# A change to a kernel

A Trainium2 kernel in raw Bass. Each change is traced through the code before it is run; then its result is given, and at the end why.

## The inputs

The reference program's inputs, by name, type and shape:

~~~text
x: float32 [64, 128, 256]
adj: float32 [64, 128, 128]
nodemask: float32 [64, 128]
L0_gnn_Wqk: float32 [256, 512]
L0_gnn_Wv: float32 [256, 256]
L0_ffn_W_gate: float32 [256, 8]
L0_ffn_b_gate: float32 [8]
L0_ffn_W_thr: float32 [256, 1]
L0_ffn_b_thr: float32 [1]
L0_ffn_W_exp: float32 [8, 256, 256]
L0_ffn_b_exp: float32 [8, 256]
L1_gnn_W1: float32 [256, 256]
L1_gnn_b1: float32 [256]
L1_gnn_W2: float32 [256, 256]
L1_gnn_b2: float32 [256]
L1_gnn_W3: float32 [256, 256]
L1_gnn_b3: float32 [256]
L1_ffn_expert_weights: float32 [2048, 2]
L1_ffn_expert_indices: int32 [2048, 2]
L1_ffn_w1: float32 [8, 256, 1024]
L1_ffn_w2: float32 [8, 1024, 256]
~~~

## The kernel

This version passes the check below. Parts that the changes do not touch are left out, as marked.

~~~python
from contextlib import ExitStack
import concourse.bass as bass
from concourse import mybir
ALU = mybir.AluOpType
ACT = mybir.ActivationFunctionType
AX = mybir.AxisListType
F32 = mybir.dt.float32
F32R = mybir.dt.float32r
I32 = mybir.dt.int32
P = 128
EPS = 1e-5
MAX_THRESHOLD = 0.25
ENGINES = 5
TINY = 1e-30
EXPERT_BANK = (3, 4, 5, 4)
SUPPORT_BANK = (1, 1, 6)
AGG_BANK = (7, 7, 6)
QUAD = 32
class Graph:
    def __init__(self, n, half, par, quarter=None, slot=None):
        self.n, self.half, self.par = n, half, par
        self.quarter, self.slot = (n // 4, n % 4) if isinstance(n, int) else (quarter, slot)
    def plus(self, k):
        total = self.par + k
        if self.slot is None:
            return Graph(self.n + k, self.half + total // 2, total % 2)
        of_four = self.slot + k
        return Graph(self.n + k, self.half + total // 2, total % 2, self.quarter + of_four // 4, of_four % 4)
def wait_from(eng, sem, value):
    if not (isinstance(value, int) and value <= 0):
        eng.wait_ge(sem, value)
def pairs_of_graphs(eng, body, first, last):
    with eng.Fori(first // 2, last // 2) as half:
        for par in range(2):
            body(Graph(half * 2 + par, half, par))
def second_pair(body):
    for n in (2, 3):
        body(Graph(n, 1, n - 2))
# ... lines 39 to 42 left out
def split_product(pe, out, lhs, rhs, first, last):
    (lhs_hi, lhs_lo), (rhs_hi, rhs_lo) = lhs, rhs
    pe.matmul(out, lhs_lo, rhs_hi, start=first, stop=False)
    pe.matmul(out, lhs_hi, rhs_lo, start=False, stop=False)
    return pe.matmul(out, lhs_hi, rhs_hi, start=False, stop=last)
def build(nc, x, adj, nodemask, Wqk, Wv, W_gate, b_gate, W_thr, b_thr, W_exp, b_exp,
          W1, b1, W2, b2, W3, b3, moe_weights, moe_indices, moe_w1, moe_w2, out):
    B, N, D = x.shape
    A = Wqk.shape[1] // 2
    E = W_gate.shape[1]
    ME, _, F = moe_w1.shape
    T, TOP = moe_indices.shape
    KD = D // P
    KF = F // P
# ... lines 57 to 69 stand in the diff
        def sb(name, shape, dt=F32, stack=ctx):
            return stack.enter_context(nc.sbuf_tensor(name, shape, dt))
        sems = {}
        def sem(name):
            if name not in sems:
                sems[name] = ctx.enter_context(nc.semaphore(name))
            return sems[name]
        bank = [ctx.enter_context(nc.psum_tensor(f"bank{i}", [P, 512], F32)) for i in range(8)]
# ... lines 78 to 81 left out
        wraw = sb("wraw", [P, 2 * KD * F])
# ... lines 83 to 85 left out
        NGATE = E + 2
# ... lines 87 to 100 left out
        p_all = sb("p_all", [P, B])
# ... lines 102 to 116 stand in the diff
        texp_i = sb("texp_i", [P, TILES], I32)
# ... lines 118 to 178 left out
        late = ExitStack()
# ... lines 180 to 187 stand in the diff
        my = [sb(f"my{i}", [P, HALVES * D], F32, late) for i in range(2)]
        fx = sb("fx", [P, D], F32, late)
        fy = [sb(f"fy{k}", [P, D], F32, late) for k in range(TOP)]
        fslot = sb("fslot", [P, TOP], I32, late)
        facc = sb("facc", [P, D], F32, late)
        fo = sb("fo", [P, D], F32, late)
        late.close()
        setup = ExitStack()
        qkv_raw = sb("qkv_raw", [P, KD * (2 * A + D)], F32, setup)
        qkT = sb("qkT", [P, 2 * KD * D], F32, setup)
        gnn_raw = sb("gnn_raw", [P, 3 * KD * D], F32, setup)
        mv_f = sb("mv_f", [P, KD * 2 * D], F32, setup)
# ... lines 200 to 207 stand in the diff
        graw = gate_raw[:, :].rearrange("p (k n) -> p k n", k=KD)
# ... lines 209 to 214 stand in the diff
                     for i in range(2)] for last, at in W2_AT.items()}
        gw3 = [t[:, 0:3 * QUAD].rearrange("p (r c) -> p r c", c=QUAD)[:, :, 0:E] for t in gw]
# ... lines 217 to 222 stand in the diff
        BEFORE = TT + 6
        COMBINE = BEFORE + 4
        assert COMBINE + 2 * TT <= B - 4 and COMBINE % 2 == 0
        block = ctx.enter_context(nc.Block())
# ... lines 227 to 241 stand in the diff
            eng.sem_inc(sem("passed"), 1)
        def norm_stats(dve, src, bufs, name, n, between=None):
            st, mean_var, _, _ = bufs
            step = sem(name + "_step")
            nc.vector.bn_stats(st[:, :], src).then_inc(step, 1)
            if between is not None:
                between()
            own_wait(dve, (step, n * 2 + 1))
            nc.vector.bn_aggr(mean_var[:, :], st[:, :]).then_inc(step, 1)
        def norm_rstd(pool, bufs, name, n):
            _, mean_var, veps, rs = bufs
            own_wait(pool, (sem(name + "_step"), n * 2 + 2))
            nc.gpsimd.tensor_scalar(veps[:, :], mean_var[:, 1:2], EPS, None, ALU.add).then_inc(
                sem(name + "_veps"), 1)
            pool.wait_ge(sem(name + "_veps"), n + 1)
            nc.gpsimd.tensor_tensor(rs[:, :], veps[:, :], minus_half[:, :], ALU.pow).then_inc(
                sem(name + "_rstd"), 1)
        def norm_apply(dve, src, dst, bufs, name, n):
            _, mean_var, _, rs = bufs
            dve.wait_ge(sem(name + "_rstd"), n + 1)
            nc.vector.tensor_scalar(dst, src, mean_var[:, 0:1], rs[:, 0:1], ALU.subtract, ALU.mult).then_inc(
                sem(name + "_normed"), 1)
        LNA, LNB = (stats, mv, veps, rstd), (statsb, mvb, vepsb, rstdb)
        LNM = tuple(zip(statsm, mvm, vepsm, rstdm))
        @block.sync
        def _(sp):
# ... lines 268 to 307 left out
            def stash(g):
                sp.wait_ge(sem("adjT_kept"), g.n + 1)
                sp.wait_ge(sem("v_kept"), g.n + 1)
                sp.dma_start(kept[bass.ds(g.n, 1)].rearrange("o p d -> (o p) d"), st[g.slot][:, :]).then_inc(
# ... lines 312 to 316 left out
            def load_and_zero(g):
                load_and_stash(g)
                if g.par == 0:
                    sp.dma_start(xg[bass.ds((g.half - 1) * SLOTS, SLOTS), :].rearrange("(h p) d -> p h d", p=P),
# ... lines 321 to 327 stand in the diff
            for n in range(B - 4, B):
# ... lines 329 to 332 left out
            def load2(g):
                wait_from(sp, sem("x1_ready"), g.n - 1)
                sp.dma_start(vin[g.par][:, :], kept[bass.ds(g.n, 1), :, 0:D].rearrange("o p d -> (o p) d")).then_inc(
                    sem(f"x_in{g.par}"), 16)
                sp.dma_start(xin[g.par][:, :], x[bass.ds(g.n, 1)].rearrange("o p d -> (o p) d")).then_inc(
# ... lines 338 to 342 left out
            def store(g):
                sp.wait_ge(sem("x3_ready"), g.n + 1)
                sp.dma_start(out[bass.ds(g.n, 1)].rearrange("o p d -> (o p) d"), xo[g.par][:, :]).then_inc(
                    sem(f"x3_out{g.par}"), 16)
            def step(g, load=True):
                if not isinstance(g.n, int) or g.n >= 3:
                    store(g.plus(-3))
                if load:
                    load2(g.plus(4))
# ... lines 352 to 377 stand in the diff
                    load_w1(g.n + 1)
# ... lines 379 to 383 left out
            def load_x3(t):
                wait_from(sp, sem("f1"), t)
                sp.dma_start(fx[:, :], out[bass.ds(t, 1)].rearrange("o p d -> (o p) d")).then_inc(sem("fx_in"), 16)
# ... lines 387 to 401 left out
            sp.wait_ge(sem("scattered"), 16 * TOP * TT)
# ... lines 403 to 405 left out
            step(Graph(BEFORE - 2, BEFORE // 2 - 1, 0))
# ... lines 407 to 413 stand in the diff
            step(Graph(BEFORE + 1, BEFORE // 2, 1))
            pairs_of_graphs(sp, step, BEFORE + 2, COMBINE)
# ... lines 416 to 435 left out
        def _(pool):
# ... lines 437 to 439 left out
            nc.gpsimd.memset(gad[:, E:E + 1], TINY).then_inc(sem("consts_set"), 1)
# ... lines 441 to 443 left out
            nc.gpsimd.affine_select(out=ident[:, :], in_=ident[:, :], compare_op=ALU.not_equal, fill=1.0,
                                    base=0, pattern=[[-1, P]], channel_multiplier=1).then_inc(sem("ident_set"), 1)
# ... lines 446 to 455 stand in the diff
                nc.gpsimd.memset(t[:, :], 0.0).then_inc(sem("rows_zeroed"), 1)
# ... lines 457 to 463 left out
            nc.gpsimd.tensor_tensor(gnn_lo[:, :], gnn_raw[:, :], gnn_hi[:, :].bitcast(F32),
                                    ALU.subtract).then_inc(sem("gnn_split"), 1)
# ... lines 466 to 499 left out
            def step(g, nx2=True, b1=True, b2=True, routed=None, rows=None, summed=None):
                if routed is not None:
                    slots_out(routed)
                if summed is not None:
                    slots_in(summed)
                if b1:
                    add_b3(g.plus(-1))
                if nx2:
                    attend(g.plus(2))
                if routed is not None:
                    scatter(routed, 0)
                if summed is not None:
                    gather(summed, 0)
                if b2:
                    split_agg(2, g.plus(-2))
                if nx2:
                    norm_rstd(pool, LNA, "c", g.n + 2)
                if rows is not None:
                    rstd_rows(rows)
                if routed is not None:
                    scatter(routed, 1)
                if summed is not None:
                    gather(summed, 1)
                if b1:
                    split_agg(1, g.plus(-1))
                norm_rstd(pool, LNB, "d", g.n)
# ... lines 526 to 533 left out
            def slots_in(t):
                own_wait(pool, (sem("fy_in"), t * (16 * TOP)), (sem("f2"), t))
                nc.gpsimd.tensor_copy(fslot[:, :], slot_i[:, bass.ds(t * TOP, TOP)]).then_inc(sem("gidx_ready"), 1)
            def gather(t, k):
                own_wait(pool, (sem("gidx_ready"), t + 1))
                nc.gpsimd.indirect_dma_start(
                    out=fy[k][:, :], out_offset=None, in_=yg[:, :],
                    in_offset=bass.IndirectOffsetOnAxis(ap=fslot[:, k:k + 1], axis=0)).then_inc(sem("fy_in"), 16)
# ... lines 542 to 556 stand in the diff
                    rstd_rows(g.n + 2)
            pool.wait_ge(sem("b3_in"), 16)
            attend(Graph(0, 0, 0))
            norm_rstd(pool, LNA, "c", 0)
            attend(Graph(1, 0, 1))
            norm_rstd(pool, LNA, "c", 1)
# ... lines 563 to 569 stand in the diff
            step(Graph(BEFORE - 3, BEFORE // 2 - 2, 1))
            step(Graph(BEFORE - 2, BEFORE // 2 - 1, 0), rows=0)
            step(Graph(BEFORE - 1, BEFORE // 2 - 1, 1))
# ... lines 573 to 579 stand in the diff
                g = Graph(half * 2, half, 0)
# ... lines 581 to 591 left out
        def _(act):
# ... lines 593 to 620 left out
            def second(g):
# ... lines 622 to 626 left out
            def both(g):
# ... lines 628 to 694 left out
            def step(g, nxt=True, nx2=True, b1=True, b2=True, rows=None):
                one, two = g.plus(-1), g.plus(-2)
                keep_gwT(g)
                if nx2:
                    scale_v(g.plus(2))
                if b2:
                    relu(1, two)
                if nxt:
                    hi_a(g.plus(1))
                if b1:
                    hi_agg(0, one, keep=False)
                keep_bias(g)
                if b2:
                    hi_agg(2, two)
                if nxt:
                    gate_exp(g.plus(1))
                if b1:
                    relu(0, one)
                if rows is not None:
                    high_rows(rows)
                if b1:
                    hi_agg(1, one)
            def prepare(j):
                high_rows(j)
                high_w1(j)
# ... lines 720 to 730 stand in the diff
                else:
                    wait_from(act, sem("layer2_done"), j)
                act.wait_ge(sem("w2_in"), (j + 1) * 16)
                for q in range(2):
                    at = W2_AT[last] + q * HW // 2
                    nc.scalar.copy(msplit[:, at:at + HW // 2],
                                   wraw[:, HW + q * HW // 2:HW + (q + 1) * HW // 2]).then_inc(sem("w2_hi"), 1)
            def gelu(g):
# ... lines 739 to 752 stand in the diff
                split_w2(g.n - 1)
                gelu(g)
# ... lines 755 to 769 left out
# ... lines 770 to 776 stand in the diff
            keep_y(Graph(TILES - 1, (TILES - 1) // 2, (TILES - 1) % 2))
            step(Graph(BEFORE + 1, BEFORE // 2, 1))
            pairs_of_graphs(act, step, BEFORE + 2, B - 2)
# ... lines 780 to 789 left out
        def _(dve):
# ... lines 791 to 796 left out
            count = 0
            def step_done(ins):
                nonlocal count
                ins.then_inc(sem("routed"), 1)
                count += 1
# ... lines 802 to 808 stand in the diff
            for e in range(ME):
                nc.vector.tensor_scalar(oh3[:, e, :], ri_f[:, :], float(e), None, ALU.is_equal).then_inc(
# ... lines 811 to 816 left out
            def running_sum(bufs, width):
                cur, shift = 0, 1
                while shift < width:
                    dve.wait_ge(sem("routed"), count)
                    src, dst = bufs[cur], bufs[1 - cur]
                    step_done(nc.vector.tensor_tensor(dst[..., shift:], src[..., shift:], src[..., :width - shift],
                                                      ALU.add))
                    step_done(nc.vector.tensor_copy(dst[..., :shift], src[..., :shift]))
                    cur, shift = 1 - cur, shift * 2
                dve.wait_ge(sem("routed"), count)
                return cur
            step_done(nc.vector.tensor_copy(scan[0][:, :], bank[1][:, 0:ME * NG]))
            cur = running_sum(sc3, NG)
            step_done(nc.vector.tensor_copy(counts[:, :], sc3[cur][:, :, NG - 1]))
# ... lines 831 to 861 stand in the diff
                                    ALU.subtract).then_inc(sem("mv_split"), 1)
            phase_end(dve, 1)
            def low_first(g):
                dve.wait_ge(sem("a_hi"), g.n + 1)
                wait_from(dve, sem("qv_done"), g.n - 1)
                nc.vector.tensor_tensor(xT_lo[g.par][:, :], bank[g.par][:, 0:D], xT_hi[g.par][:, :].bitcast(F32),
                                        ALU.subtract).then_inc(sem("a_split"), 1)
# ... lines 869 to 879 left out
            def both(g, ahead=2):
# ... lines 881 to 1047 left out
            def add_first(t):
# ... lines 1049 to 1051 left out
                nc.vector.scalar_tensor_tensor(out=facc[:, :], in0=fy[0][:, :], scalar=rw[:, bass.ds(t * TOP, 1)],
                                               in1=fx[:, :], op0=ALU.mult, op1=ALU.add).then_inc(sem("f1"), 1)
            def add_second(t):
                dve.wait_ge(sem("f1"), t + 1)
                wait_from(dve, sem("fo_out"), t * 16)
                nc.vector.scalar_tensor_tensor(out=fo[:, :], in0=fy[1][:, :], scalar=rw[:, bass.ds(t * TOP + 1, 1)],
                                               in1=facc[:, :], op0=ALU.mult, op1=ALU.add).then_inc(sem("f2"), 1)
            def norm_rows(j):
                rows_stats(j)
# ... lines 1061 to 1094 stand in the diff
                    norm_rows(g.n + 2)
# ... lines 1096 to 1118 left out
            low_rows(0)
# ... lines 1120 to 1126 stand in the diff
                g = Graph(half * 2, half, 0)
# ... lines 1128 to 1143 left out
        def _(pe):
# ... lines 1145 to 1154 left out
            for c in range(2):
                for a in range(KD):
                    for k in range(KD):
                        src = qkv_raw[:, k * 2 * A + c * A + a * P:k * 2 * A + c * A + (a + 1) * P]
                        last = nc.tensor.transpose(bank[3 + c][:, a * D + k * P:a * D + (k + 1) * P], src,
# ... lines 1160 to 1162 left out
            for k in range(KD):
                for a in range(KD):
                    last = nc.tensor.matmul(bank[5][:, k * D:(k + 1) * D],
# ... lines 1166 to 1182 left out
            def products(g):
# ... lines 1184 to 1189 left out
                for k in range(KD):
                    s = slice(k * P, (k + 1) * P)
                    last = split_product(nc.tensor, bank[4 + g.par][:, :],
# ... lines 1193 to 1195 left out
            def both(g):
# ... lines 1197 to 1214 left out
            def gate(g):
# ... lines 1216 to 1222 left out
                for k in range(1, KD):
                    last = nc.tensor.matmul(bank[2][:, 0:2 * NGATE], xT_hi[g.par][:, k * P:(k + 1) * P],
# ... lines 1225 to 1227 left out
            def experts(g, c, k):
# ... lines 1229 to 1232 left out
                last = split_product(nc.tensor, bank[EXPERT_BANK[c]][:, :], (xT_hi[g.par][:, s], xT_lo[g.par][:, s]),
# ... lines 1234 to 1244 left out
            def aggregate(l, g):
# ... lines 1246 to 1256 left out
                for c in range(KD):
                    last = nc.tensor.matmul(bank[AGG_BANK[l]][:, c * P:(c + 1) * P], src[:, c * P:(c + 1) * P],
                                            adjTs[g.par][:, :], start=True, stop=True)
                last.then_inc(sem(f"agg{l}_done"), 1)
            def support(l, g):
# ... lines 1262 to 1268 left out
                to = bank[SUPPORT_BANK[l]][:, 0:D]
# ... lines 1270 to 1272 left out
                for k in range(KD):
                    s = slice(k * P, (k + 1) * P)
                    last = split_product(nc.tensor, to, (aT_hi[l][:, s], aT_lo[l][:, s]),
                                         (gnh[:, l, k, :], gnl[:, l, k, :]), l == 2 and k == 0, k == KD - 1)
                last.then_inc(sem(f"sup{l}_done"), 1)
            def step(g, nxt=True, b1=True, b2=True, rows=None, begin=False):
# ... lines 1279 to 1307 left out
                    experts(new, 0, 0)
# ... lines 1309 to 1344 stand in the diff
                last.then_inc(sem("layer2_done"), 1)
            def tile_step(g):
                layer1(g.n)
# ... lines 1348 to 1363 left out
            pe.wait_ge(sem("gwT_split"), BEFORE)
# ... lines 1365 to 1371 stand in the diff
            step(Graph(BEFORE, BEFORE // 2, 0), begin=True)
            pe.wait_ge(sem("hid0_ready"), BEFORE)
            layer2(Graph(TILES - 1, (TILES - 1) // 2, (TILES - 1) % 2))
            pe.wait_ge(sem("y_ready"), TILES)
# ... lines 1376 to 1408 left out
~~~

## The check

Each version is built for the chip and then run in the instruction-level simulator with its race detector on. The run must end, and the outputs must be finite and agree with the reference within bounds. A version can fail by a data race, a semaphore race, a deadlock, NaN or inf, wrong values, a read of memory that it has not written, or a refusal by the build. The simulator fills memory that was never written with NaN and refuses most reads of bytes that still belong to an earlier tile.

## Change 1, to the kernel above

~~~diff
--- before.py
+++ after.py
@@ -57,13 +57,17 @@
     TT = T // P
     SLOTS = 256
     HALVES = SLOTS // P
-    TILES = (T * TOP + ME * (SLOTS - 1)) // SLOTS
+    BLOCKS = (T * TOP + ME * (P - 1)) // P
+    WIDE = 16
+    NARROW = BLOCKS - WIDE * HALVES
+    TILES = WIDE + NARROW
+    ZEROED = 21
     NG = TT * TOP
     MAXT = T * TOP // SLOTS
     INV = 1.0 / float(A) ** 0.5
-    assert TILES * HALVES % 4 == 2 and B % 4 == 0 and N == P and D == A == 2 * P and E == ME == 8
-    xg = nc.dram_tensor("routed_x", [TILES * SLOTS, D], F32)
-    yg = nc.dram_tensor("routed_y", [TILES * SLOTS, D], F32)
+    assert WIDE == T * TOP // SLOTS and WIDE == 2 * (NARROW + 1) and BLOCKS * P <= ZEROED * SLOTS and B % 4 == 0 and N == P and D == A == 2 * P and E == ME == 8
+    xg = nc.dram_tensor("routed_x", [ZEROED * SLOTS, D], F32)
+    yg = nc.dram_tensor("routed_y", [ZEROED * SLOTS, D], F32)
     kept = nc.dram_tensor("kept", [B, P, D + P], F32)
     ctx = ExitStack()
     with ctx:
@@ -102,15 +106,19 @@
         ri_i = sb("ri_i", [P, NG], I32)
         rw = sb("rw", [P, NG])
         ri_f = sb("ri_f", [P, NG])
-        ends = [sb(f"ends{i}", [P, ME]) for i in range(2)]
+        ends = [sb(f"ends{i}", [P, 2 * ME]) for i in range(2)]
         counts = sb("counts", [P, ME])
-        first_slot = sb("first_slot", [P, ME])
-        ntiles = sb("ntiles", [P, ME])
-        base = sb("base", [P, ME])
-        steps_i = sb("steps_i", [P, MAXT], I32)
-        steps_f = sb("steps_f", [P, MAXT])
-        tiles_i = sb("tiles_i", [P, TILES], I32)
-        tiles_f = sb("tiles_f", [P, TILES])
+        steps_i = sb("steps_i", [P, 2 * MAXT], I32)
+        steps_f = sb("steps_f", [P, 2 * MAXT])
+        tiles_i = sb("tiles_i", [P, 2 * (TILES + 1)], I32)
+        tiles_f = sb("tiles_f", [P, 2 * (TILES + 1)])
+        of_kind = sb("of_kind", [P, 2 * ME])
+        bases = sb("bases", [P, 2 * ME])
+        spare = sb("spare", [P, 4])
+        past = sb("past", [P, ME])
+        offsets = sb("offsets", [P, 3 * ME])
+        wide_tile = sb("wide_tile", [P, TILES])
+        owner = sb("owner", [P, 2 * TILES])
         slot_f = sb("slot_f", [P, NG])
         slot_i = sb("slot_i", [P, NG], I32)
         texp_f = sb("texp_f", [P, TILES])
@@ -180,8 +188,7 @@
         msplit = sb("msplit", [P, 4 * KD * F], F32R, late)
         mx = sb("mx", [P, HALVES * D], F32, late)
         mxn = sb("mxn", [P, HALVES * D], F32, late)
-        mT_hi = sb("mT_hi", [P, KD * SLOTS], F32R, late)
-        mT_lo = sb("mT_lo", [P, KD * SLOTS], F32R, late)
+        mT = sb("mT", [P, 2 * KD * SLOTS], F32R, late)
         hf = [sb(f"hf{i}", [P, 512], F32, late) for i in range(KF // 2)]
         h_hi = [sb(f"h_hi{i}", [P, KF * SLOTS], F32R, late) for i in range(2)]
         h_lo = [sb(f"h_lo{i}", [P, KF * SLOTS], F32R, late) for i in range(2)]
@@ -200,8 +207,8 @@
         onehot = sb("onehot", [P, ME * NG], F32, setup)
         scan = [sb(f"scan{i}", [P, ME * NG], F32, setup) for i in range(2)]
         ranks = sb("ranks", [P, ME * NG], F32, setup)
-        cmp_n = sb("cmp_n", [P, ME * MAXT], F32, setup)
-        cmp_t = sb("cmp_t", [P, TILES * ME], F32, setup)
+        cmp_n = sb("cmp_n", [P, 2 * ME * MAXT], F32, setup)
+        cmp_t = sb("cmp_t", [P, 2 * TILES * ME], F32, setup)
         setup.close()
         mvh, mvl = (t[:, :].rearrange("p (k n) -> p k n", k=KD) for t in (mv_hi, mv_lo))
         gnh, gnl = (t[:, :].rearrange("p (l k n) -> p l k n", l=3, k=KD) for t in (gnn_hi, gnn_lo))
@@ -209,6 +216,7 @@
         gsplit = gate_split[:, :].rearrange("p (k t n) -> p k t n", k=KD, t=2)
         HW = KD * F
         exh, exl = (wsplit[:, i * 2 * HW:(i + 1) * 2 * HW].rearrange("p (k n) -> p k n", k=KD) for i in range(2))
+        w1raw = wraw[:, 0:HW].rearrange("p (k n) -> p k n", k=KD)
         m1h, m1l = (msplit[:, i * HW:(i + 1) * HW].rearrange("p (k n) -> p k n", k=KD) for i in range(2))
         W2_AT = {True: 0, False: 2 * HW}
         m2 = {last: [msplit[:, at + i * HW:at + (i + 1) * HW].rearrange("p (k n) -> p k n", k=KF)
@@ -217,6 +225,13 @@
         oh3 = onehot[:, :].rearrange("p (e g) -> p e g", e=ME)
         sc3 = [s[:, :].rearrange("p (e g) -> p e g", e=ME) for s in scan]
         rk3 = ranks[:, :].rearrange("p (e g) -> p e g", e=ME)
+        end3 = [t[:, :].rearrange("p (c e) -> p c e", c=2) for t in ends]
+        kind3, base3 = (t[:, :].rearrange("p (c e) -> p c e", c=2) for t in (of_kind, bases))
+        off3 = offsets[:, :].rearrange("p (c e) -> p c e", c=3)
+        own3 = owner[:, :].rearrange("p (c t) -> p c t", c=2)
+        index3 = tiles_f[:, :].rearrange("p (c t) -> p c t", c=2)[:, :, 0:TILES]
+        mT_hi, mT_lo = mT[:, 0:KD * SLOTS], mT[:, KD * SLOTS:2 * KD * SLOTS]
+        mT4 = mT[:, 0:KD * SLOTS].rearrange("p (k t n) -> p k t n", k=KD, t=2)
         PENULT, LAST = Graph(B - 2, B // 2 - 1, 0), Graph(B - 1, B // 2 - 1, 1)
         CHUNKS = 2 * HW // D
         HIGH_FROM, LOW_FROM = 8, 10
@@ -227,15 +242,24 @@
         def phase_end(eng, k):
             eng.drain().then_inc(sem("phase_done"), 1)
             eng.wait_ge(sem("phase_done"), ENGINES * k)
-        def steps_of_tiles(eng, step):
-            last_pair = (TILES - 2) // 2 * 2
-            step(Graph(1, 0, 1))
-            second_pair(step)
-            pairs_of_graphs(eng, step, 4, last_pair)
-            for n in range(last_pair, TILES):
+        ORDER = []
+        for n in range(NARROW):
+            ORDER += [2 * n, 2 * n + 1, WIDE + n]
+        ORDER += [WIDE - 2, WIDE - 1]
+        def halves(j):
+            return HALVES if ORDER[j] < WIDE else 1
+        def uses(j, h):
+            return sum(1 for i in range(j) if halves(i) > h)
+        def narrow(j):
+            return sum(1 for i in range(j) if halves(i) == 1)
+        def rows_of(j):
+            at = ORDER[j] * SLOTS if halves(j) == HALVES else WIDE * SLOTS + (ORDER[j] - WIDE) * P
+            return slice(at, at + halves(j) * P)
+        def steps_of_tiles(step):
+            for n in range(1, TILES):
                 step(Graph(n, n // 2, n % 2))
         def has_next(g, ahead):
-            return not isinstance(g.n, int) or g.n + ahead < TILES
+            return g.n + ahead < TILES
         def own_wait(eng, *waits):
             for s, v in waits:
                 wait_from(eng, s, v)
@@ -321,7 +345,7 @@
                                  zeros[:, :].unsqueeze(1).broadcast_to([P, HALVES, D])).then_inc(
                         sem("slots_zeroed"), 16)
             sp.wait_ge(sem("consts_set"), 3)
-            zeroed_by = 2 + TILES * HALVES
+            zeroed_by = 2 + 2 * ZEROED
             second_pair(load_and_zero)
             fours_of_graphs(sp, load_and_zero, 4, zeroed_by)
             fours_of_graphs(sp, load_and_stash, zeroed_by, B)
@@ -352,26 +376,25 @@
                 load_adj(g)
             def load_rows(j):
                 for h in range(HALVES):
-                    wait_from(sp, sem(f"m{h}_normed"), j)
-                sp.dma_start(mx[:, :].rearrange("p (h d) -> p h d", h=HALVES),
-                             xg[bass.ds(j * SLOTS, SLOTS), :].rearrange("(h p) d -> p h d", p=P)).then_inc(
-                    sem("rows_in"), 16)
+                    wait_from(sp, sem(f"m{h}_normed"), uses(j, h))
+                sp.dma_start(mx[:, 0:halves(j) * D].rearrange("p (h d) -> p h d", d=D),
+                             xg[rows_of(j), :].rearrange("(h p) d -> p h d", p=P)).then_inc(sem("rows_in"), 16)
             def load_w1(j):
-                e = sp.value_load(texp_i[0:1, bass.ds(j, 1)], min_val=0, max_val=ME - 1)
+                e = sp.value_load(texp_i[0:1, ORDER[j]:ORDER[j] + 1], min_val=0, max_val=ME - 1)
                 wait_from(sp, sem("w1_split"), j * KD)
                 sp.dma_start(wraw[:, 0:HW].rearrange("p (k n) -> p k n", k=KD),
                              moe_w1[bass.ds(e, 1)].rearrange("o (k p) n -> p (o k) n", p=P)).then_inc(
                     sem("w1_in"), 16)
             def load_w2(j):
-                e = sp.value_load(texp_i[0:1, bass.ds(j, 1)], min_val=0, max_val=ME - 1)
-                wait_from(sp, sem("w2_split"), j)
+                e = sp.value_load(texp_i[0:1, ORDER[j]:ORDER[j] + 1], min_val=0, max_val=ME - 1)
+                wait_from(sp, sem("w2_split"), j * 2)
                 sp.dma_start(wraw[:, HW:2 * HW].rearrange("p (k n) -> p k n", k=KF),
                              moe_w2[bass.ds(e, 1)].rearrange("o (k p) n -> p (o k) n", p=P)).then_inc(
                     sem("w2_in"), 16)
             def store_tile(g):
                 sp.wait_ge(sem("y_ready"), g.n + 1)
-                sp.dma_start(yg[bass.ds(g.n * SLOTS, SLOTS), :].rearrange("(h p) d -> p h d", p=P),
-                             my[g.par][:, :].rearrange("p (h d) -> p h d", h=HALVES)).then_inc(
+                sp.dma_start(yg[rows_of(g.n), :].rearrange("(h p) d -> p h d", p=P),
+                             my[g.par][:, 0:halves(g.n) * D].rearrange("p (h d) -> p h d", d=D)).then_inc(
                     sem(f"y_out{g.par}"), 16)
             def tile_step(g):
                 if has_next(g, 1):
@@ -407,7 +430,7 @@
             load_rows(1)
             step(Graph(BEFORE - 1, BEFORE // 2 - 1, 1))
             load_rows(2)
-            steps_of_tiles(sp, tile_step)
+            steps_of_tiles(tile_step)
             store_tile(Graph(TILES - 2, (TILES - 2) // 2, (TILES - 2) % 2))
             step(Graph(BEFORE, BEFORE // 2, 0))
             store_tile(Graph(TILES - 1, (TILES - 1) // 2, (TILES - 1) % 2))
@@ -446,10 +469,15 @@
             pool.wait_ge(sem("consts_set"), 5)
             nc.gpsimd.affine_select(out=below[:, :], in_=ones[:, :], compare_op=ALU.is_gt, fill=0.0,
                                     base=0, pattern=[[1, P]], channel_multiplier=-1).then_inc(sem("below_set"), 1)
-            nc.gpsimd.iota(steps_i[:, :], pattern=[[SLOTS, MAXT]], base=0, channel_multiplier=0).then_inc(
+            nc.gpsimd.iota(steps_i[:, :], pattern=[[P, 2], [SLOTS, MAXT]], base=0, channel_multiplier=0).then_inc(
                 sem("iotas_set"), 1)
-            nc.gpsimd.iota(tiles_i[:, :], pattern=[[1, TILES]], base=0, channel_multiplier=0).then_inc(
-                sem("iotas_set"), 1)
+            nc.gpsimd.iota(tiles_i[:, 0:TILES + 1], pattern=[[1, TILES + 1]], base=-WIDE,
+                           channel_multiplier=0).then_inc(sem("iotas_set"), 1)
+            second = TILES + 1
+            nc.gpsimd.iota(tiles_i[:, second:second + WIDE], pattern=[[1, WIDE]], base=0,
+                           channel_multiplier=0).then_inc(sem("iotas_set"), 1)
+            nc.gpsimd.iota(tiles_i[:, second + WIDE:2 * second], pattern=[[1, (NARROW + 1) // 2], [0, 2]], base=WIDE,
+                           channel_multiplier=0).then_inc(sem("iotas_set"), 1)
             pool.wait_ge(sem("consts_set"), 2)
             norm_rstd(pool, LNA, "a", 0)
             for t in gw:
@@ -542,15 +570,16 @@
             def step_and_scatter(g):
                 step(g, routed=g.plus(-3))
             def rstd_rows(j):
-                for h in range(HALVES):
-                    norm_rstd(pool, LNM[h], f"m{h}", j)
+                for h in range(halves(j)):
+                    norm_rstd(pool, LNM[h], f"m{h}", uses(j, h))
             def split_h(g):
                 wait_from(pool, sem("layer2_done"), g.n - 1)
+                width = 2 * halves(g.n) * P
                 for q in range(KF // 2):
                     pool.wait_ge(sem("gelu"), g.n * (KF // 2) + (q + 1))
-                    nc.gpsimd.tensor_tensor(h_lo[g.par][:, q * 512:(q + 1) * 512], hf[q][:, :],
-                                            h_hi[g.par][:, q * 512:(q + 1) * 512].bitcast(F32),
-                                            ALU.subtract).then_inc(sem("h_split"), 1)
+                    s = slice(q * width, (q + 1) * width)
+                    nc.gpsimd.tensor_tensor(h_lo[g.par][:, s], hf[q][:, 512 - width:512],
+                                            h_hi[g.par][:, s].bitcast(F32), ALU.subtract).then_inc(sem("h_split"), 1)
             def tile_step(g):
                 split_h(g)
                 if has_next(g, 2):
@@ -563,7 +592,7 @@
             step(Graph(0, 0, 0), b1=False, b2=False)
             step(Graph(1, 0, 1), b2=False)
             step(Graph(2, 1, 0))
-            pool.wait_ge(sem("slots_zeroed"), 16 * TILES)
+            pool.wait_ge(sem("slots_zeroed"), 16 * ZEROED)
             step_and_scatter(Graph(3, 1, 1))
             pairs_of_graphs(pool, step_and_scatter, 4, BEFORE - 4)
             step_and_scatter(Graph(BEFORE - 4, BEFORE // 2 - 2, 0))
@@ -573,7 +602,7 @@
             rstd_rows(1)
             split_h(Graph(0, 0, 0))
             rstd_rows(2)
-            steps_of_tiles(pool, tile_step)
+            steps_of_tiles(tile_step)
             pairs_of_graphs(pool, step, BEFORE, COMBINE)
             own_wait(pool, (sem("y_out0"), 16 * ((TILES + 1) // 2)), (sem("y_out1"), 16 * (TILES // 2)))
             def pair_and_sum(half):
@@ -720,11 +749,16 @@
             def high_rows(j):
                 act.wait_ge(sem("m_turned"), j + 1)
                 wait_from(act, sem("layer1_done"), 4 * j)
-                nc.scalar.copy(mT_hi[:, :], bank[0][:, :]).then_inc(sem("m_hi"), 1)
+                if halves(j) == HALVES:
+                    nc.scalar.copy(mT_hi, bank[0][:, :]).then_inc(sem("m_hi"), 1)
+                else:
+                    nc.scalar.copy(mT4[:, :, 0, :], bank[0][:, 0:D].rearrange("p (k n) -> p k n", k=KD)).then_inc(
+                        sem("m_hi"), 1)
             def high_w1(j):
                 act.wait_ge(sem("w1_in"), (j + 1) * 16)
-                for k in range(KD):
-                    nc.scalar.copy(m1h[:, k, :], wraw[:, k * F:(k + 1) * F]).then_inc(sem("w1_hi"), 1)
+                for c in range(2):
+                    f = slice(c * F // 2, (c + 1) * F // 2)
+                    nc.scalar.copy(m1h[:, :, f], w1raw[:, :, f]).then_inc(sem("w1_hi"), 1)
             def split_w2(j, last=False):
                 if last:
                     act.wait_ge(sem("layer1_done"), 4 * TILES)
@@ -739,14 +773,20 @@
                 j = g.n
                 wait_from(act, sem("layer2_done"), j - 1)
                 for q in range(KF // 2):
-                    act.wait_ge(sem("layer1_done"), j * 4 + (q + 1))
-                    wait_from(act, sem("h_split"), (j - 1) * 4 + (q + 1))
-                    nc.scalar.activation(h_hi[g.par][:, q * 512:(q + 1) * 512], bank[2 + q][:, :], ACT.Gelu)
-                    nc.scalar.activation(hf[q][:, :], bank[2 + q][:, :], ACT.Gelu).then_inc(sem("gelu"), 1)
+                    if halves(j) == HALVES:
+                        act.wait_ge(sem("layer1_done"), j * 4 + (q + 1))
+                        wait_from(act, sem("h_split"), (j - 1) * 4 + (q + 1))
+                        nc.scalar.activation(h_hi[g.par][:, q * 512:(q + 1) * 512], bank[2 + q][:, :], ACT.Gelu)
+                        nc.scalar.activation(hf[q][:, :], bank[2 + q][:, :], ACT.Gelu).then_inc(sem("gelu"), 1)
+                    else:
+                        act.wait_ge(sem("h_summed"), narrow(j) * 4 + (q + 1))
+                        nc.scalar.activation(h_hi[g.par][:, q * 256:(q + 1) * 256], hf[q][:, 0:256], ACT.Gelu)
+                        nc.scalar.activation(hf[q][:, 256:512], hf[q][:, 0:256], ACT.Gelu).then_inc(sem("gelu"), 1)
             def keep_y(g):
                 act.wait_ge(sem("layer2_done"), g.n + 1)
                 wait_from(act, sem(f"y_out{g.par}"), g.half * 16)
-                nc.scalar.copy(my[g.par][:, :], bank[1][:, :]).then_inc(sem("y_ready"), 1)
+                width = halves(g.n) * D
+                nc.scalar.copy(my[g.par][:, 0:width], bank[1][:, 0:width]).then_inc(sem("y_ready"), 1)
             def tile_step(g):
                 if not (isinstance(g.n, int) and g.n == 1):
                     keep_y(g.plus(-2))
@@ -770,7 +810,7 @@
             step(Graph(BEFORE - 1, BEFORE // 2 - 1, 1), rows=0)
             gelu(Graph(0, 0, 0))
             prepare(1)
-            steps_of_tiles(act, tile_step)
+            steps_of_tiles(tile_step)
             split_w2(TILES - 1, last=True)
             keep_y(Graph(TILES - 2, (TILES - 2) // 2, (TILES - 2) % 2))
             step(Graph(BEFORE, BEFORE // 2, 0))
@@ -802,7 +842,7 @@
                 return count
             dve.wait_ge(sem("route_in"), 16)
             indices = step_done(nc.vector.tensor_copy(ri_f[:, :], ri_i[:, :]))
-            dve.wait_ge(sem("iotas_set"), 2)
+            dve.wait_ge(sem("iotas_set"), 4)
             step_done(nc.vector.tensor_copy(steps_f[:, :], steps_i[:, :]))
             iotas = step_done(nc.vector.tensor_copy(tiles_f[:, :], tiles_i[:, :]))
             dve.wait_ge(sem("routed"), indices)
@@ -831,31 +871,56 @@
             dve.wait_ge(sem("routed"), step_done(nc.vector.tensor_tensor(
                 ranks[:, :], scan[cur][:, :], bank[1][:, 0:ME * NG], ALU.subtract)))
             step_done(nc.vector.tensor_tensor(ranks[:, :], ranks[:, :], bank[1][:, ME * NG:2 * ME * NG], ALU.add))
-            dve.wait_ge(sem("routed"), step_done(nc.vector.tensor_tensor(
-                cmp_n[:, :].rearrange("p (e m) -> p e m", e=ME),
-                counts[:, :].unsqueeze(2).broadcast_to([P, ME, MAXT]),
-                steps_f[:, :].unsqueeze(1).broadcast_to([P, ME, MAXT]), ALU.is_gt)))
-            dve.wait_ge(sem("routed"), step_done(nc.vector.tensor_reduce(
-                ntiles[:, :], cmp_n[:, :].rearrange("p (e m) -> p e m", e=ME), AX.X, ALU.add)))
-            step_done(nc.vector.tensor_copy(ends[0][:, :], ntiles[:, :]))
-            cur = running_sum([t[:, :] for t in ends], ME)
-            step_done(nc.vector.tensor_tensor(base[:, :], ends[cur][:, :], ntiles[:, :], ALU.subtract))
-            dve.wait_ge(sem("routed"), step_done(nc.vector.tensor_tensor(
-                cmp_t[:, :].rearrange("p (t e) -> p t e", e=ME),
-                tiles_f[:, :].unsqueeze(2).broadcast_to([P, TILES, ME]),
-                ends[cur][:, :].unsqueeze(1).broadcast_to([P, TILES, ME]), ALU.is_ge)))
-            dve.wait_ge(sem("routed"), step_done(nc.vector.tensor_reduce(
-                texp_f[:, :], cmp_t[:, :].rearrange("p (t e) -> p t e", e=ME), AX.X, ALU.add)))
+            def then_wait(ins):
+                dve.wait_ge(sem("routed"), step_done(ins))
+            then_wait(nc.vector.tensor_tensor(
+                cmp_n[:, :].rearrange("p (c e m) -> p c e m", c=2, e=ME),
+                counts[:, :].unsqueeze(1).unsqueeze(3).broadcast_to([P, 2, ME, MAXT]),
+                steps_f[:, :].rearrange("p (c m) -> p c m", c=2).unsqueeze(2).broadcast_to([P, 2, ME, MAXT]), ALU.is_gt))
+            then_wait(nc.vector.tensor_reduce(
+                of_kind[:, :], cmp_n[:, :].rearrange("p (e m) -> p e m", m=MAXT), AX.X, ALU.add))
+            pairs, singles = kind3[:, 1, :], kind3[:, 0, :]
+            then_wait(nc.vector.tensor_tensor(singles, singles, pairs, ALU.subtract))
+            step_done(nc.vector.tensor_copy(ends[0][:, :], of_kind[:, :]))
+            cur = running_sum(end3, ME)
+            wide_in_all = end3[cur][:, 1, ME - 1:ME]
+            minus_free, excess, shift = spare[:, 0:1], spare[:, 1:2], spare[:, 2:3]
+            step_done(nc.vector.tensor_tensor(bases[:, :], ends[cur][:, :], of_kind[:, :], ALU.subtract))
+            step_done(nc.vector.tensor_scalar(minus_free, wide_in_all, float(WIDE), float(WIDE), ALU.min, ALU.subtract))
+            step_done(nc.vector.tensor_scalar(excess, wide_in_all, float(WIDE), float(WIDE), ALU.max, ALU.subtract))
+            then_wait(nc.vector.tensor_scalar(wide_tile[:, :], index3[:, 1, :], wide_in_all, None, ALU.is_lt))
+            step_done(nc.vector.scalar_tensor_tensor(out=shift, in0=excess, scalar=-2.0, in1=minus_free, op0=ALU.mult,
+                                                     op1=ALU.subtract))
+            step_done(nc.vector.tensor_scalar(past[:, :], base3[:, 0, :], minus_free, 0.0, ALU.add, ALU.max))
+            step_done(nc.vector.scalar_tensor_tensor(out=off3[:, 0, :], in0=base3[:, 0, :], scalar=wide_in_all, in1=pairs,
+                                                     op0=ALU.add, op1=ALU.subtract))
+            step_done(nc.vector.tensor_copy(off3[:, 1, :], base3[:, 1, :]))
+            step_done(nc.vector.tensor_copy(off3[:, 2, :], pairs))
+            then_wait(nc.vector.tensor_scalar(index3[:, 0, 0:WIDE], index3[:, 0, 0:WIDE], wide_in_all, float(WIDE),
+                                              ALU.subtract, ALU.add))
+            step_done(nc.vector.tensor_scalar(index3[:, 0, WIDE:TILES], index3[:, 0, WIDE:TILES], shift, None, ALU.add))
+            then_wait(nc.vector.scalar_tensor_tensor(out=off3[:, 0, :], in0=past[:, :], scalar=-0.5, in1=off3[:, 0, :],
+                                                     op0=ALU.mult, op1=ALU.add))
+            then_wait(nc.vector.tensor_tensor(off3[:, 0, :], off3[:, 0, :], off3[:, 1, :], ALU.subtract))
+            step_done(nc.vector.tensor_tensor(
+                cmp_t[:, :].rearrange("p (c t e) -> p c t e", c=2, e=ME),
+                index3.unsqueeze(3).broadcast_to([P, 2, TILES, ME]),
+                end3[cur].unsqueeze(2).broadcast_to([P, 2, TILES, ME]), ALU.is_ge))
+            then_wait(nc.vector.tensor_scalar(offsets[:, :], offsets[:, :], float(SLOTS), None, ALU.mult))
+            def for_all(k):
+                return off3[:, k, :].unsqueeze(2).broadcast_to([P, ME, NG])
+            step_done(nc.vector.tensor_reduce(owner[:, :], cmp_t[:, :].rearrange("p (t e) -> p t e", e=ME), AX.X, ALU.add))
+            then_wait(nc.vector.tensor_tensor(sc3[0], rk3, for_all(2), ALU.is_ge))
+            step_done(nc.vector.tensor_tensor(own3[:, 1, :], own3[:, 1, :], own3[:, 0, :], ALU.subtract))
+            then_wait(nc.vector.tensor_tensor(sc3[1], sc3[0], for_all(0), ALU.mult))
+            step_done(nc.vector.tensor_tensor(own3[:, 1, :], own3[:, 1, :], wide_tile[:, :], ALU.mult))
+            then_wait(nc.vector.tensor_tensor(sc3[0], sc3[1], for_all(1), ALU.add))
+            step_done(nc.vector.tensor_tensor(texp_f[:, :], own3[:, 1, :], own3[:, 0, :], ALU.add))
+            then_wait(nc.vector.tensor_tensor(sc3[1], sc3[0], rk3, ALU.add))
             step_done(nc.vector.tensor_scalar(texp_i[:, :], texp_f[:, :], float(ME - 1), None, ALU.min))
-            dve.wait_ge(sem("routed"), step_done(nc.vector.tensor_scalar(
-                first_slot[:, :], base[:, :], float(SLOTS), None, ALU.mult)))
-            for e in range(ME):
-                step_done(nc.vector.scalar_tensor_tensor(
-                    out=sc3[0][:, e, :], in0=rk3[:, e, :], scalar=first_slot[:, e:e + 1], in1=oh3[:, e, :],
-                    op0=ALU.add, op1=ALU.mult))
-            dve.wait_ge(sem("routed"), count)
-            dve.wait_ge(sem("routed"), step_done(nc.vector.tensor_reduce(
-                slot_f[:, :], scan[0][:, :].rearrange("p (e g) -> p g e", e=ME), AX.X, ALU.add)))
+            then_wait(nc.vector.tensor_tensor(sc3[0], sc3[1], oh3, ALU.mult))
+            then_wait(nc.vector.tensor_reduce(
+                slot_f[:, :], scan[0][:, :].rearrange("p (e g) -> p g e", e=ME), AX.X, ALU.add))
             step_done(nc.vector.tensor_copy(slot_i[:, :], slot_f[:, :]))
             dve.wait_ge(sem("mv_hi"), 1)
             nc.vector.tensor_tensor(mv_lo[:, :], mv_f[:, :], mv_hi[:, :].bitcast(F32),
@@ -1061,34 +1126,48 @@
                 rows_apply(j)
             def rows_stats(j):
                 dve.wait_ge(sem("rows_in"), (j + 1) * 16)
-                for h in range(HALVES):
-                    norm_stats(dve, mx[:, h * D:(h + 1) * D], LNM[h], f"m{h}", j)
+                for h in range(halves(j)):
+                    norm_stats(dve, mx[:, h * D:(h + 1) * D], LNM[h], f"m{h}", uses(j, h))
             def rows_apply(j):
                 wait_from(dve, sem("m_turned"), j)
-                for h in range(HALVES):
-                    norm_apply(dve, mx[:, h * D:(h + 1) * D], mxn[:, h * D:(h + 1) * D], LNM[h], f"m{h}", j)
+                for h in range(halves(j)):
+                    norm_apply(dve, mx[:, h * D:(h + 1) * D], mxn[:, h * D:(h + 1) * D], LNM[h], f"m{h}", uses(j, h))
             def prepare(j):
                 low_rows(j)
                 low_w1(j)
             def low_rows(j):
                 dve.wait_ge(sem("m_hi"), j + 1)
-                nc.vector.tensor_tensor(mT_lo[:, :], bank[0][:, :], mT_hi[:, :].bitcast(F32),
-                                        ALU.subtract).then_inc(sem("m_split"), 1)
-            def low_w1(j, parts=range(KD)):
-                for k in parts:
-                    dve.wait_ge(sem("w1_hi"), j * 2 + (k + 1))
-                    nc.vector.tensor_tensor(m1l[:, k, :], wraw[:, k * F:(k + 1) * F],
-                                            m1h[:, k, :].bitcast(F32), ALU.subtract).then_inc(sem("w1_split"), 1)
+                if halves(j) == HALVES:
+                    low = nc.vector.tensor_tensor(mT_lo, bank[0][:, :], mT_hi.bitcast(F32), ALU.subtract)
+                else:
+                    low = nc.vector.tensor_tensor(mT4[:, :, 1, :], bank[0][:, 0:D].rearrange("p (k n) -> p k n", k=KD),
+                                                  mT4[:, :, 0, :].bitcast(F32), ALU.subtract)
+                low.then_inc(sem("m_split"), 1)
+            def sum_h(j):
+                for q in range(KF // 2):
+                    dve.wait_ge(sem("layer1_done"), j * 4 + (q + 1))
+                    wait_from(dve, sem("h_split"), (j - 1) * 4 + (q + 1))
+                    both = bank[2 + q][:, :].rearrange("p (m t n) -> p m t n", m=2, t=2)
+                    nc.vector.tensor_tensor(hf[q][:, 0:256].rearrange("p (m n) -> p m n", m=2), both[:, :, 0, :],
+                                            both[:, :, 1, :], ALU.add).then_inc(sem("h_summed"), 1)
+            def low_w1(j, parts=range(2)):
+                for c in parts:
+                    dve.wait_ge(sem("w1_hi"), j * 2 + (c + 1))
+                    f = slice(c * F // 2, (c + 1) * F // 2)
+                    nc.vector.tensor_tensor(m1l[:, :, f], w1raw[:, :, f], m1h[:, :, f].bitcast(F32),
+                                            ALU.subtract).then_inc(sem("w1_split"), 1)
             def low_w2(j, last_tile=False):
                 for q in range(2):
                     dve.wait_ge(sem("w2_hi"), j * 2 + (q + 1))
                     lo = W2_AT[last_tile] + HW + q * HW // 2
-                    last = nc.vector.tensor_tensor(msplit[:, lo:lo + HW // 2],
-                                                   wraw[:, HW + q * HW // 2:HW + (q + 1) * HW // 2],
-                                                   msplit[:, lo - HW:lo - HW // 2].bitcast(F32), ALU.subtract)
-                last.then_inc(sem("w2_split"), 1)
+                    nc.vector.tensor_tensor(msplit[:, lo:lo + HW // 2],
+                                            wraw[:, HW + q * HW // 2:HW + (q + 1) * HW // 2],
+                                            msplit[:, lo - HW:lo - HW // 2].bitcast(F32), ALU.subtract).then_inc(
+                        sem("w2_split"), 1)
             def tile_step(g):
                 low_w2(g.n - 1)
+                if halves(g.n) == 1:
+                    sum_h(g.n)
                 if has_next(g, 1):
                     prepare(g.n + 1)
                 if has_next(g, 2):
@@ -1120,7 +1199,7 @@
             norm_rows(1)
             prepare(1)
             norm_rows(2)
-            steps_of_tiles(dve, tile_step)
+            steps_of_tiles(tile_step)
             low_w2(TILES - 1, last_tile=True)
             pairs_of_graphs(dve, step, BEFORE, COMBINE)
             def pair_and_sum(half):
@@ -1309,36 +1388,45 @@
                 if b1:
                     aggregate(1, one)
             def turn_tile(j):
-                for h in range(HALVES):
-                    pe.wait_ge(sem(f"m{h}_normed"), j + 1)
+                for h in range(halves(j)):
+                    pe.wait_ge(sem(f"m{h}_normed"), uses(j, h) + 1)
                 wait_from(pe, sem("m_split"), j)
+                width = halves(j) * P
                 for k in range(KD):
-                    for h in range(HALVES):
-                        last = nc.tensor.transpose(bank[0][:, k * SLOTS + h * P:k * SLOTS + (h + 1) * P],
+                    for h in range(halves(j)):
+                        last = nc.tensor.transpose(bank[0][:, k * width + h * P:k * width + (h + 1) * P],
                                                    mxn[:, h * D + k * P:h * D + (k + 1) * P], ident[:, :])
                 last.then_inc(sem("m_turned"), 1)
-            def layer1(j, parts=range(KF // 2)):
+            def layer1(j):
                 pe.wait_ge(sem("m_split"), j + 1)
-                pe.wait_ge(sem("w1_split"), (j + 1) * KD)
-                for q in parts:
+                for q in range(KF // 2):
+                    if q % 2 == 0:
+                        pe.wait_ge(sem("w1_split"), j * 2 + q // 2 + 1)
                     wait_from(pe, sem("gelu"), (j - 1) * 4 + (q + 1))
                     for m in (2 * q, 2 * q + 1):
+                        f = slice(m * P, (m + 1) * P)
+                        to = bank[2 + q][:, (m % 2) * SLOTS:(m % 2 + 1) * SLOTS]
                         for k in range(KD):
-                            f, s = slice(m * P, (m + 1) * P), slice(k * SLOTS, (k + 1) * SLOTS)
-                            last = split_product(nc.tensor, bank[2 + q][:, (m % 2) * SLOTS:(m % 2 + 1) * SLOTS],
-                                                 (m1h[:, k, f], m1l[:, k, f]), (mT_hi[:, s], mT_lo[:, s]),
-                                                 k == 0, k == KD - 1)
+                            s = slice(k * SLOTS, (k + 1) * SLOTS)
+                            if halves(j) == HALVES:
+                                last = split_product(nc.tensor, to, (m1h[:, k, f], m1l[:, k, f]),
+                                                     (mT_hi[:, s], mT_lo[:, s]), k == 0, k == KD - 1)
+                            else:
+                                nc.tensor.matmul(to, m1l[:, k, f], mT[:, s], start=(k == 0), stop=False)
+                                last = nc.tensor.matmul(to, m1h[:, k, f], mT[:, s], start=False, stop=(k == KD - 1))
                     last.then_inc(sem("layer1_done"), 1)
             def layer2(g):
                 j = g.n
-                m2h, m2l = m2[isinstance(j, int) and j == TILES - 1]
-                pe.wait_ge(sem("w2_split"), j + 1)
+                m2h, m2l = m2[j == TILES - 1]
                 wait_from(pe, sem("y_ready"), j)
-                for h in range(HALVES):
+                for h in range(halves(j)):
                     for m in range(KF):
+                        if h == 0 and m % (KF // 2) == 0:
+                            pe.wait_ge(sem("w2_split"), j * 2 + m // (KF // 2) + 1)
                         if h == 0 and m % 2 == 0:
                             pe.wait_ge(sem("h_split"), j * 4 + (m // 2 + 1))
-                        s = slice(m * SLOTS + h * P, m * SLOTS + (h + 1) * P)
+                        at = m * halves(j) * P + h * P
+                        s = slice(at, at + P)
                         last = split_product(nc.tensor, bank[1][:, h * D:(h + 1) * D],
                                              (h_hi[g.par][:, s], h_lo[g.par][:, s]),
                                              (m2h[:, m, :], m2l[:, m, :]), m == 0, m == KF - 1)
@@ -1365,7 +1453,7 @@
             pe.wait_ge(sem("gneg_ready"), BEFORE + 1)
             layer1(0)
             turn_tile(1)
-            steps_of_tiles(pe, tile_step)
+            steps_of_tiles(tile_step)
             pe.wait_ge(sem("gelu"), TILES * (KF // 2))
             pe.wait_ge(sem("m_split"), TILES)
             pe.wait_ge(sem("y_ready"), TILES - 1)
~~~

### Trace

1. Hunks in order.
- Sizes: BLOCKS, WIDE, NARROW, ZEROED; `xg` and `yg` shrink.
- Small routing tiles: wider `ends`, `steps`, `tiles`; new `of_kind`, `bases`, `spare`, `past`, `offsets`, `wide_tile`, `owner`.
- `mT_hi` and `mT_lo` merge into `mT`; `cmp_n` and `cmp_t` grow; new views.
- `steps_of_tiles` unrolled, with ORDER, `halves`, `uses`, `narrow`, `rows_of`.
- Sync: `zeroed_by`, row, weight and store DMAs, `w2_split` doubled.
- Pool: iotas (4), `rstd_rows`, `split_h`, `slots_zeroed`.
- Scalar: `high_rows`, `high_w1`, `gelu`, `keep_y`.
- Vector: routing arithmetic, `low_rows`, new `sum_h`, `low_w1`, `low_w2`.
- PE: `turn_tile`, `layer1`, `layer2`.

2. Sizes. WIDE = 16 = T*TOP // 256, so T*TOP lies in 4096..4351; with T*TOP = 4096, BLOCKS = (4096 + 1016) // 128 = 39, NARROW = 7, TILES = 23. The assert asks 16 == 2*(7+1), which holds, and 39*128 = 4992 <= 21*256 = 5376. ORDER is 0, 1, 16, 2, 3, 17, ..., 12, 13, 22, 14, 15: 23 entries. Positions 2, 5, ..., 20 are narrow.

3. Zeroing. `zeroed_by` = 44. Even graphs 2..42 have half 1..21, so 21 DMAs fill blocks 0..20 and `slots_zeroed` ends at 336 = 16 * ZEROED. The pool wait agrees.

4. Routing indices. The four iotas fill 24 + 16 + 8 = 48 columns, and the wait is now 4. The second row holds 0..15, then 16, 16, 17, 17 and so on. With W pairs, a single s below the free count must go to slot (W+s)*256. `off3[:,0]` gives base + W - pairs, which matches after the rank's own pairs are included. A single past the free wide tiles loses half of `past`: with W = 10, free = 6, s = 8 it gives 18 - 1 = 17, and the target is 16 + 2/2 = 17. For W = 17, s = 0 it gives 17, the target being 16 + excess 1. The tile side has shift = -2*excess + free, so narrow tile 18 has index 2 + 6 = 8, also agreeing.

5. Are the routing reads ordered? `minus_free` and `excess` are issued before `then_wait(... wide_tile ...)`, which waits for the whole count, and `shift` reads them after it. `index3[:, 0, WIDE:TILES]` reads `shift` after the following `then_wait`. `off3` is scaled after such a wait and before `for_all` reads it. `own3` is subtracted after the wait following its reduction. Values are small integers and halves, exact in fp32. The in-place updates name the same elements for input and output. This group closes.

6. Normalisation counts. `uses(j, 0)` = j, and `uses(j, 1)` skips narrow tiles: for j = 3 it is 2. Statistics, rstd, apply, `turn_tile` (`+ 1`) and `load_rows` all use it. At j = 3, `m1_normed` must be 2, and tiles 0 and 1 supplied exactly that.

7. Is `mT` overwritten early? In a narrow tile the layout is (k, hi/lo, 128) in the first 512 columns. `high_rows(2)` waits `layer1_done` >= 8, after tiles 0 and 1. `low_rows(2)` follows `m_hi` >= 3 and so inherits that. `layer1` waits `m_split` >= 3, which covers both halves. `mT[:, s]` of 256 columns is hi then lo; the products m1l and m1h fall into the left and right halves of `to`. `k == 0` starts each group, and the groups in a bank follow one another, so their cleared bits do not break a sum. All 512 columns are written.

8. Weights. `w1_split` rises 2 per tile by halves of F; `layer1` waits 2j+1 at q = 0 and 2j+2 at q = 2, matching m = 0..3 and 4..7 with KF = 8. `w2_split` now rises 2 per tile; `load_w2` waits 2j, and `layer2` waits 2j+1 at m = 0 and 2j+2 at m = 4. The halves match the copied columns.

9. `hf` in narrow tile 2. DVE writes `hf[q][:, 0:256]` after `layer1_done` 8+q+1 and `h_split` 4+q+1, so Pool has finished tile 1's read. ACT waits `h_summed` q+1 (`narrow(2)` = 0), reads 0:256 and writes 256:512. Pool with width 256 reads `hf[q][:, 256:512]`. Tile 3's wide gelu waits `h_split` 8+q+1, after Pool and hence both ACT reads. Tile 5 uses `narrow` = 1, thresholds 5..8. PE rewrites bank 2+q after `gelu`, which now follows the sum. Could this new chain form a cycle? `low_w2(g.n-1)` precedes `sum_h` on DVE and needs `w2_hi` of the previous tile. The printed ACT `tile_step` issues `split_w2(g.n - 1)` before `gelu(g)`, so no circle appears there.

10. Are the operands of the new instruction legal? `both = bank[2 + q][:, :].rearrange("p (m t n) -> p m t n", m=2, t=2)` is a view of a `psum_tensor`. The instruction is `nc.vector.tensor_tensor(hf[q]..., both[:, :, 0, :], both[:, :, 1, :], ALU.add)`. Both tensor inputs are therefore PSUM. The Trainium skill, "PSUM — Partial Sum Buffer", allows a VectorE instruction at most one tensor input from PSUM; given two, the chip reads the second as zeros without an error. Neither input is a pointer scalar, and the instruction is no match pair, so neither exception applies.

11. Does any other printed vector line do this? `low_rows` pairs `bank[0]` with `mT4` in SBUF; the ranks lines pair one bank with SBUF. `sum_h` stands alone, and it is reached for j = 2, 5, ..., 20 whatever the routing. No line moves either half to SBUF first.

12. What would the effect be? On silicon the sum loses the right half, which is the product with the low part of the rows. That leaves a rounding-size error in seven tiles, possibly inside the bounds. A build that enforces the operand rule stops before any run. The Trainium skill does not say whether the builder checks it, only that the chip stays silent.

13. Remaining places. `keep_y` and `store_tile` use 256 columns for narrow tiles, all written by `layer2` with h = 0. `layer2` reads `at = m*128`, matching the narrow h layout q*256 + (m%2)*128. The `y_out` totals are 12 and 11 stores, as the gather waits. Persistent SBUF growth is under 1 KiB and the total cannot be formed.

14. Weighing. Synchronisation, routing and layouts agree on the traced lines. The one certain breach is `sum_h` with two PSUM tensor inputs, on every schedule and in the built code. Being a static operand rule, it would be met first as a build refusal; less likely are a silent wrong value or a tolerated result.

Verdict before the run: the build refuses it (chance of passing: 17 in 100).

### Result

The version was refused by the build.

~~~text
AssertionError: tensor_tensor: in0 and in1 cannot both be in PSUM; an instruction reads at most one non-scalar input from PSUM (copy one to SBUF first)
  line 1202, in _: steps_of_tiles(tile_step)
  line 260, in steps_of_tiles: step(Graph(n, n // 2, n % 2))
  line 1170, in tile_step: sum_h(g.n)
  line 1151, in sum_h: nc.vector.tensor_tensor(hf[q][:, 0:256].rearrange("p (m n) -> p m n", m=2), both[:, :, 0, :],
~~~

## Trying a fix

Step 10 found this fault. The refused call at line 1151 is the add in `sum_h`: `both[:, :, 0, :]` is in0 and `both[:, :, 1, :]` is in1, both from `bank[2 + q]`. Line 1170 is its call in the tile step. A one-input reduction supplies the sum.

~~~diff
--- before.py
+++ after.py
@@ -1148,7 +1148,7 @@
                     dve.wait_ge(sem("layer1_done"), j * 4 + (q + 1))
                     wait_from(dve, sem("h_split"), (j - 1) * 4 + (q + 1))
-                    both = bank[2 + q][:, :].rearrange("p (m t n) -> p m t n", m=2, t=2)
-                    nc.vector.tensor_tensor(hf[q][:, 0:256].rearrange("p (m n) -> p m n", m=2), both[:, :, 0, :],
-                                            both[:, :, 1, :], ALU.add).then_inc(sem("h_summed"), 1)
+                    both = bank[2 + q][:, :].rearrange("p (m t n) -> p m n t", m=2, t=2)
+                    nc.vector.tensor_reduce(hf[q][:, 0:256].rearrange("p (m n) -> p m n", m=2), both,
+                                            AX.X, ALU.add).then_inc(sem("h_summed"), 1)
             def low_w1(j, parts=range(2)):
                 for c in parts:
~~~

The reduction reads one PSUM view with the two halves innermost, adds the same pairs and writes the same 256 columns of `hf[q]`. It stays one instruction with one increment, so every wait keeps its count and no space is added. The risks are the builder's handling of the four-dimensional view and a fault in the PE part, which is built after the refused line. Both look small beside the ordering already traced. Chance of passing: 82 in 100.

The patched version passed the check.

The run confirms that the single-input reduction builds and that the whole patched version meets the check's bounds and detectors, though it was not run on a chip. The patch cures the fault: the reduction adds the same column pairs with one PSUM input. It adds no order and gives up no part of the change, and no other printed vector line takes two PSUM inputs. The one hunk was tested alone.

## Why change 1 failed

The rule that decides the case is the limit on the page "PSUM — Partial Sum Buffer" of the Trainium skill: a VectorE instruction takes at most one tensor input from PSUM. Before the change the hidden layer's banks went straight to the scalar engine's Gelu, one bank per activation, and the printed vector lines that read a bank paired it with an SBUF tensor or only copied it.

On a chip. The build refuses this version, so no program exists and nothing reaches a chip.

The trace in hindsight. The trace's forecast was right. Step 10 decided it: it traced the two views to one PSUM tensor and ruled out the exceptions. Step 11 holds too, since no other printed vector line has that pairing. One sentence of step 4 is false: the four iotas do not fill 48 columns. Three of them fill the 48 columns of `tiles_i`, and the first fills the 2 * 16 = 32 columns of `steps_i`; the wait for 4 is right all the same.

The refusal settles the doubt in step 12 whether the builder checks the rule. The pass of the patched version, which keeps every other line of the change, supports the routing, count and `hf` conclusions of steps 3 to 9. The search for a cycle in step 9 used only the printed part of the scalar `tile_step`; the rest is left out, and the run ended without a deadlock.

To carry over. When a change adds a two-input VectorE instruction on matmul results, trace each input through its views to the tensor it came from: two slices of one PSUM bank are two PSUM inputs, just as slices of two banks are, and the build refuses them in `tensor_tensor`. A `[P, 1]` pointer scalar does not count towards the limit.
